# A change to a kernel

A Trainium2 kernel in raw Bass for eight cores. Each change is traced through the code before it is run; then its result is given, and at the end why.

## The inputs

From the reference program:

~~~python
kernel_name = 'mk_seq_preln_d1_jaxref_1024_4d04ab'
def setup_inputs(seed: int = 0):
    np.random.seed(seed)
    _w = jnp.asarray
    def _L0_attn_setup():
        import jax, jax.numpy as jnp
        import numpy as np
        B, S, D = (2, 2048, 1024)
        H = 16
        DH = D // H
        key = jax.random.key(seed)
        k1, k2, k3, k4 = jax.random.split(key, 4)
        scale = 0.02
        x = jax.random.normal(k1, (B, S, D), dtype=jnp.float32)
        W_query = jax.random.normal(k2, (D, D), dtype=jnp.float32) * scale
        W_key = jax.random.normal(k3, (D, D), dtype=jnp.float32) * scale
        W_value = jax.random.normal(k4, (D, D), dtype=jnp.float32) * scale
        return {'x': x, 'W_query': W_query, 'W_key': W_key, 'W_value': W_value}
    _L0_attn_in = _L0_attn_setup()
    def _L0_ffn_setup():
        import jax, jax.numpy as jnp
        import numpy as np
        B, S, D_MODEL, D_HIDDEN = (4, 2048, 1024, 4096)
        def act_quant(x):
            scale = 127.0 / jnp.clip(jnp.max(jnp.abs(x), axis=-1, keepdims=True), 1e-05)
            return jnp.clip(jnp.round(x * scale), -128, 127) / scale
        def weight_quant(w):
            scale = 1.0 / jnp.clip(jnp.mean(jnp.abs(w)), 1e-05)
            return jnp.clip(jnp.round(w * scale), -1, 1) / scale
        def bit_linear(x, w):
            xq = x + jax.lax.stop_gradient(act_quant(x) - x)
            wq = w + jax.lax.stop_gradient(weight_quant(w) - w)
            return jnp.einsum('bsd,hd->bsh', xq, wq)
        def depthwise_conv1d(x_bcl, w, b):
            y = jax.lax.conv_general_dilated(x_bcl, w, window_strides=(1,), padding=[(1, 1)], dimension_numbers=('NCH', 'OIH', 'NCH'), feature_group_count=x_bcl.shape[1])
            return y + b[None, :, None]
        key = jax.random.key(seed)
        ks = jax.random.split(key, 5)
        lim1 = 1.0 / np.sqrt(D_MODEL)
        lim2 = 1.0 / np.sqrt(D_HIDDEN)
        limc = 1.0 / np.sqrt(3.0)
        return {'x': jax.random.normal(ks[0], (B, S, D_MODEL), dtype=jnp.float32), 'w1': jax.random.uniform(ks[1], (D_HIDDEN, D_MODEL), jnp.float32, -lim1, lim1), 'conv_w': jax.random.uniform(ks[2], (D_HIDDEN, 1, 3), jnp.float32, -limc, limc), 'conv_b': jax.random.uniform(ks[3], (D_HIDDEN,), jnp.float32, -limc, limc), 'w2': jax.random.uniform(ks[4], (D_MODEL, D_HIDDEN), jnp.float32, -lim2, lim2)}
    _L0_ffn_in = _L0_ffn_setup()
    _d = {
        "L0_attn_x": _L0_attn_in["x"],
        "L0_attn_W_query": _L0_attn_in["W_query"],
        "L0_attn_W_key": _L0_attn_in["W_key"],
        "L0_attn_W_value": _L0_attn_in["W_value"],
        "L0_ffn_w1": _L0_ffn_in["w1"],
        "L0_ffn_conv_w": _L0_ffn_in["conv_w"],
        "L0_ffn_conv_b": _L0_ffn_in["conv_b"],
        "L0_ffn_w2": _L0_ffn_in["w2"],
    }
    _x0 = _d["L0_attn_x"]
    _d["L0_attn_x"] = jax.random.normal(jax.random.fold_in(jax.random.key(seed), 1), (8, 2048, 1024), dtype=_x0.dtype)
    del _x0
    return _d
~~~

## The kernel

This version passes the check below. Parts that the changes do not touch are left out, as marked.

~~~python
from contextlib import ExitStack
import numpy as np
import concourse.bass as bass
import concourse.mybir as mybir
from concourse.bass_utils import run_bass_kernel_spmd
F32 = mybir.dt.float32
BF16 = mybir.dt.bfloat16
F16 = mybir.dt.float16
F8 = mybir.dt.float8e4
I16 = mybir.dt.int16
AF = mybir.ActivationFunctionType
ALU = mybir.AluOpType
AX = mybir.AxisListType
S = 2048
D = 1024
H = 16
DH = 64
HID = 4096
NCORES = 8
NT = S // 128
GRP = 256
NGRP = S // GRP
VW = DH + 1
QD = 4 * GRP
HR = 12
NP = 8
RP = 8
PM = 3
def unit(t, kind, kc=None):
    at = {"full": ((0, kc, 512),), "a": ((0, 4 * t, 512),),
          "b": ((0, 4 * t + 1, 384), (384, 4 * t + 3, 128)),
          "c": ((256, 4 * t + 2, 256),)}[kind]
    return kind, at
def units_of(t):
    if t == 0:
        return [unit(t, k) for k in "abc"]
    full = [unit(t, "full", kc) for kc in range(4 * t)]
    place = {1: 4, 2: 6, 3: 4}[t]
    seq = full[:1] + [unit(t, "a"), unit(t, "b")] + full[1:]
    return seq[:place] + [unit(t, "c")] + seq[place:]
UNITS = [(t, i) + u for t in range(4) for i, u in enumerate(units_of(t))]
UN = len(UNITS)
NU = NP * UN
FIRST = [n for n, (t, i, kind, at) in enumerate(UNITS) if i == 0]
LAST = FIRST[1:] + [UN]
def unit_of(u):
    hp, s = divmod(u, UN)
    return (hp,) + UNITS[s]
def masked_before(u):
    hp, s = divmod(u, UN)
    return 12 * hp + sum(kind != "full" for t, i, kind, at in UNITS[:s])
def value_slot(u):
    hp, t, i, kind, at = unit_of(u)
    if t == 1:
        return u - i + 6 + i // 2
    return u - i + 5 + i // 2 if i < 4 else u + 3
def units_valued_in(slot):
    return [u for u in range(max(0, slot - 6), min(NU, slot - 2))
            if value_slot(u) == slot]
def build_program():
    nc = bass.Bass("TRN2", target_bir_lowering=False)
    x_h = nc.dram_tensor("x", [S, D], F32, kind="ExternalInput").ap()
    wqk_h = nc.dram_tensor("wqk", [NP, 2, 128, D], F32, kind="ExternalInput").ap()
    wv_h = nc.dram_tensor("wv", [D, D], F32, kind="ExternalInput").ap()
    w1q_h = nc.dram_tensor("w1q", [8, 128, HID], F32, kind="ExternalInput").ap()
    w2p_h = nc.dram_tensor("w2p", [128, 32 * D], F32, kind="ExternalInput").ap()
    convw_h = nc.dram_tensor("convw", [128, 96], F32, kind="ExternalInput").ap()
    convb_h = nc.dram_tensor("convb", [128, 32], F32, kind="ExternalInput").ap()
    idbf_h = nc.dram_tensor("idbf", [128, 128], BF16, kind="ExternalInput").ap()
    idf_h = nc.dram_tensor("idf", [128, 128], F32, kind="ExternalInput").ap()
    mask_h = nc.dram_tensor("mask", [128, 128], BF16, kind="ExternalInput").ap()
    negm_h = nc.dram_tensor("negm", [128, 128], BF16, kind="ExternalInput").ap()
    part32_h = nc.dram_tensor("part32", [128, 128], BF16, kind="ExternalInput").ap()
    onesf_h = nc.dram_tensor("onesf", [128, 128], F32, kind="ExternalInput").ap()
    out_h = nc.dram_tensor("out", [S, D], F32, kind="ExternalOutput").ap()
    x1scr = nc.dram_tensor("x1scr", [S, D], F32, kind="Internal").ap()
    t1scr = nc.dram_tensor("t1scr", [8, 128, HID], F8, kind="Internal").ap()
    t2scr = nc.dram_tensor("t2scr", [128, 32 * D], F8, kind="Internal").ap()
    es = ExitStack()
    with es:
        def sem(name):
            return es.enter_context(nc.semaphore(name))
        def sb(name, shape, dt, at=es):
            return at.enter_context(nc.sbuf_tensor(name, shape, dt))
        def ps(name, shape, dt, at=es):
            return at.enter_context(nc.psum_tensor(name, shape, dt))
# ... lines 87 to 122 left out
        v_epi = sem("v_epi")
        g_x1 = sem("g_x1")
# ... lines 125 to 143 left out
        a_tB = sem("a_tB")
        v_tap = sem("v_tap")
# ... lines 146 to 157 left out
        v_own = sem("v_own")
# ... lines 159 to 201 left out
        PT = sb("PT", [128, RP * 1024], BF16, esA2)
        ctx = sb("ctx", [128, 2 * 512], F32, esA2)
        psS = [ps(f"psS{i}", [128, 1024], F32, esA2) for i in range(2)]
        psPV = ps("psPV", [128, 1024], F32, esA2)
# ... lines 206 to 229 left out
        psM = [ps(f"psM{i}", [128, 512], F32, esB) for i in range(4)]
        psO = [ps(f"psO{i}", [128, 512], F32, esB) for i in range(2)]
        esB.close()
        block = es.enter_context(nc.Block())
        BEFORE = {7: 0, 9: 2, 12: 5, 14: 7}
        ASIDE = {8: 1, 10: 3, 11: 4, 13: 6, 15: 8}
        NASIDE = len(ASIDE)
        HALVES = []
# ... lines 238 to 240 left out
        HALVES = HALVES[:110]
        NSTEP = 64
        MAGIC = 12582912.0
        def wbuf_slot(n):
            return wbuf[:, (n % 2) * 2048:(n % 2 + 1) * 2048]
        def wbuf_landed(e, n):
            e.wait_ge(d_wb[n % 2], 16 * (n // 2 + 1))
        def stepped(e, k):
            if k in ASIDE.values():
                e.wait_ge(a_ws, sum(n <= k for n in ASIDE.values()))
            else:
                e.wait_ge(v_ws, k + 1 - sum(n < k for n in ASIDE.values()))
        def wv_quarter(n):
            return wvst[:, 2 * n * D:2 * (n + 1) * D]
        def t8s_slot(i):
            return t8s[:, (i % 2) * 2048:(i % 2 + 1) * 2048]
        def x1_tile(st):
            return x1[:, D * st:D * (st + 1)]
        def q_chunk(c):
            return (qkE, qkO)[c // 4 % 2][:, 512 * (c % 4):512 * (c % 4 + 1)]
        def k_chunk(c):
            at = S + 512 * (c % 4)
            return (qkE, qkO)[c // 4 % 2][:, at:at + 512]
        def pt_unit(u):
            return PT[:, (u % RP) * 1024:(u % RP + 1) * 1024]
        def batch(i):
            return [0, 1, 2] if i == 0 else [
                st for st in (2 * i + 1, 2 * i + 2) if st < NT]
        def tokens(e, st):
            if st < 5:
                e.wait_ge(g_x1, 4 * (NP - 1) + st // 4 + 1)
                return x1_tile(st)
            e.wait_ge(d_x1t[st % 4], 16 * ((st - 5) // 4 + 1))
            return x1t[:, (st % 4) * D:(st % 4 + 1) * D]
        def lcol(i, k, n):
            at = 48 * (i % 2) + 3 * k
            return lnc[:, at:at + n]
        def pcol(i, k, n):
            if i < 2:
                return lcol(i, k, n)
            at = 384 + 48 * (i % 2) + 3 * k
            return psD[:, at:at + n]
        def hs_quad(q):
            return hs[:, (q % HR) * QD:(q % HR + 1) * QD]
        def tb_quad(q):
            return tb[:, (q % 2) * QD:(q % 2 + 1) * QD]
        def hq_of(g):
            return (hqa, hqb)[g % 2]
        SCALED = {2: (0, 1), 3: (2,), 4: (3, 4), 5: (5,), 6: (6,), 7: (7,)}
        ROUNDED = {3: (0, 1), 4: (2,), 5: (3, 4), 6: (5,), 7: (6,)}
        TAKEN = (1, 3)
        MAXED = (1, 2)
        LASTQ = 8 * (NGRP - 1)
        def value_bank(n):
            return (psV[0], psV[1], psV[2], psK, psQK, psN)[n] if n < 6 \
                else psV[n % 3]
        def attention_over(e):
            e.wait_ge(t_pv, NU)
            e.wait_ge(a_exp, NU)
            e.wait_ge(v_ws, NSTEP - NASIDE)
            e.wait_ge(v_fin, 4)
            e.wait_ge(d_wo[0], 16 * 16)
            e.wait_ge(d_wo[1], 16 * 16)
        def x1_spilled(e):
            for t in range(4):
                e.wait_ge(d_x1s[t], 16)
        @block.sync
        def _(e):
            def load_x(st):
                e.dma_start(out=x1_tile(st), in_=x_h[128 * st:128 * (st + 1), :]
                            ).then_inc(d_x[st], 16)
            def load_wv(n):
                e.dma_start(
                    out=wv_quarter(n).rearrange("p (c d) -> p c d", d=D),
                    in_=wv_h[256 * n:256 * (n + 1), :]
                    .rearrange("(c p) d -> p c d", p=128)
                ).then_inc(d_wv[n], 16)
            def load_w(k):
                if k >= 2:
                    stepped(e, k - 2)
                i = k % 16
                if k // 16 in (1, 3):
                    src = w2p_h[:, 2048 * i:2048 * (i + 1)]
                else:
                    src = w1q_h[i // 2, :, 2048 * (i % 2):2048 * (i % 2 + 1)]
                e.dma_start(out=wbuf_slot(k), in_=src).then_inc(d_wb[k % 2], 16)
# ... lines 327 to 337 left out
            def store_t(i):
                stepped(e, 32 + i)
                if i < 16:
                    dst = t1scr[i // 2, :, 2048 * (i % 2):2048 * (i % 2 + 1)]
                else:
                    dst = t2scr[:, 2048 * (i - 16):2048 * (i - 15)]
                e.dma_start(out=dst, in_=t8s_slot(i)).then_inc(d_wo[i % 2], 16)
            def load_w1(q):
                if q >= 3:
                    e.wait_ge(t_mm1, 4 * (q - 2))
                e.dma_start(
                    out=w1b[:, (q % 3) * 4096:(q % 3 + 1) * 4096],
                    in_=t1scr[q % 8]
                ).then_inc(d_w1[q % 3], 16)
# ... lines 352 to 368 left out
            attention_over(e)
            def load_x1t(st):
                if st >= 9:
                    e.wait_ge(a_xqf, st - 6)
                e.dma_start(out=x1t[:, (st % 4) * D:(st % 4 + 1) * D],
                            in_=x1scr[128 * st:128 * (st + 1), :]
                            ).then_inc(d_x1t[st % 4], 16)
            def load_x1g(u):
                if u >= 2:
                    e.wait_ge(d_out[u % 2], 16 * (u // 2))
                e.dma_start(out=x1g[:, (u % 2) * D:(u % 2 + 1) * D],
                            in_=x1scr[128 * u:128 * (u + 1), :]
                            ).then_inc(d_x1g[u % 2], 16)
            def store_out(u):
                e.wait_ge(v_epi2, 2 * (u + 1))
                e.dma_start(out=out_h[128 * u:128 * (u + 1), :],
                            in_=x1g[:, (u % 2) * D:(u % 2 + 1) * D]
                            ).then_inc(d_out[u % 2], 16)
            for G in range(NGRP + 2):
                for b in range(8):
                    q = 8 * G + b + 2
                    if 3 <= q < 8 * NGRP:
                        load_w1(q)
                    if b == 1 and G >= 3:
                        store_out(2 * (G - 3) + 1)
                    if b == 2 and 3 <= G <= 9:
                        load_x1g(2 * (G - 3) + 3)
                    if b == 5 and G >= 2:
                        store_out(2 * (G - 2))
                    if b == 6 and 2 <= G <= 8:
                        load_x1g(2 * (G - 2) + 2)
                    if b in (5, 6) and 9 <= 2 * G + b + 2 < NT:
                        load_x1t(2 * G + b + 2)
                    if G == 0 and b == 2:
                        e.wait_ge(d_x1s[1], 16)
                        e.wait_ge(d_x1s[2], 16)
                        load_x1t(5)
                        load_x1t(6)
                    if G == 0 and b in (6, 7):
                        load_x1t(b + 1)
                    if G == 1 and b in (4, 5):
                        load_x1g(b - 4)
                    if 8 * G + b in (4, 6, 8, 10):
                        x1_spilled(e)
                        e.wait_ge(a_xqf, 2)
                        q4 = 4 * G + b // 2 - 2
                        e.dma_start(
                            out=w2T[:, 8 * q4 * D:8 * (q4 + 1) * D],
                            in_=t2scr[:, 8 * q4 * D:8 * (q4 + 1) * D]
                        ).then_inc(d_w2, 16)
            store_out(2 * NGRP - 1)
            e.wait_ge(d_out[0], 16 * NGRP)
            e.wait_ge(d_out[1], 16 * NGRP)
        @block.gpsimd
        def _(e):
            def load_wqk(hp, w):
                if 2 * hp + w >= 1:
                    e.wait_ge(g_wqk, 2 * hp + w)
                e.dma_start(out=wqkst[:], in_=wqk_h[hp, w]).then_inc(d_wqk, 16)
            def cast_wqk(hp, w):
                if hp >= 2:
                    e.wait_ge(t_qk, 8 * (hp - 1))
                e.wait_ge(d_wqk, 16 * (2 * hp + w + 1))
                at = ((hp % 2) * 2 + w) * D
                e.tensor_copy(wqkb[:, at:at + 512], wqkst[:, 0:512])
                e.tensor_copy(wqkb[:, at + 512:at + 1024],
                              wqkst[:, 512:1024]).then_inc(g_wqk, 1)
            def square(c, w):
                if c >= 2:
                    e.wait_ge(t_nrm, 2 * (c - 2) + w + 1)
                at = 1024 * w + 512 * (c % 2)
                if w == 0:
                    e.wait_ge(v_q, c + 1)
                    src = q_chunk(c)
                else:
                    e.wait_ge(a_k, c + 1)
                    src = k_chunk(c)
                e.tensor_tensor(sqb[:, at:at + 512], src, src,
                                ALU.mult).then_inc(g_sq, 1)
            own = 0
            def norm_product(c):
# ... lines 450 to 456 left out
                if t == 0:
                    e.tensor_tensor(prod, low, qn[:, at:at + 1], ALU.mult
                                    ).then_inc(g_prod, 1)
                else:
                    before = (kn if t == 1 else kmin)[:, at - 1:at]
                    e.wait_ge(g_own, own)
# ... lines 463 to 467 left out
            def place_bias(d):
                e.wait_ge(a_c, d + 1)
                if d >= 4:
                    e.wait_ge(a_exp, UN * (d // 2 - 2) + LAST[2 * (d % 2) + 1])
                at = 2 * (d % 4)
                e.tensor_scalar(nbias[:, at:at + 2], smalls[:, 26:28], -4.0,
                                -80.0, ALU.mult, ALU.max).then_inc(g_bias, 1)
            def mask_unit(u):
                hp, t, i, kind, at = unit_of(u)
                e.wait_ge(a_exp, u + 1)
                sl = pt_unit(u).rearrange("p (h w) -> p h w", w=512)
                for n, (x0, kc, width) in enumerate(at):
                    part = sl[:, :, x0:x0 + 128]
                    inst = e.tensor_tensor(
                        part, part,
                        maskt[:].unsqueeze(1).to_broadcast([128, 2, 128]),
                        ALU.mult)
                inst.then_inc(g_mask, 1)
            def add_ctx(hp, t):
                it = 4 * hp + t
                e.wait_ge(v_epi, it + 1)
                xsl = x1[:, 4 * t * D:(4 * t + 4) * D].rearrange(
                    "p (m d) -> p m d", d=D)
                for m in range(4):
                    xm = xsl[:, m, 128 * hp:128 * (hp + 1)]
                    inst = e.tensor_tensor(
                        xm, xm, ctx[:, 512 * (it % 2) + 128 * m:
                                    512 * (it % 2) + 128 * (m + 1)], ALU.add)
                inst.then_inc(g_x1, 1)
            def spill_x1(t):
                e.wait_ge(g_x1, 4 * (NP - 1) + t + 1)
                e.dma_start(
                    out=x1scr[512 * t:512 * (t + 1), :]
                    .rearrange("(m p) d -> p m d", p=128),
                    in_=x1[:, 4 * t * D:(4 * t + 4) * D].rearrange(
                        "p (m d) -> p m d", d=D)).then_inc(d_x1s[t], 16)
            def round_first(st):
                e.wait_ge(v_lnc, 1)
                e.wait_ge(g_x1, 4 * (NP - 1) + 1)
                e.wait_ge(t_sc, UN * (NP - 1))
                e.wait_ge(t_nrm, 8 * NP)
                if st >= 1:
                    e.wait_ge(g_xqs, st)
                e.tensor_scalar(xqf[:, (st % 2) * D:(st % 2 + 1) * D],
                                x1_tile(st), lcol(0, 8, 3)[:, st:st + 1],
                                lcol(0, 9, 3)[:, st:st + 1],
                                ALU.mult, ALU.add).then_inc(g_xqf, 1)
# ... lines 515 to 528 left out
            def place_guards():
                e.wait_ge(t_qk, 8 * NP)
                ap = xqT[:].rearrange("p (c s) -> p c s", s=S + 2)
                e.memset(ap[:, :, 0:1], 0.0)
                e.memset(ap[:, :, S + 1:S + 2], 0.0).then_inc(g_guard, 1)
            def cast_wv(n):
                e.wait_ge(d_wv[n], 16)
                if n == 0:
                    e.tensor_copy(Wvb[:, 0:D], wvst[:, 0:D])
                at = (2 * n + 1) * D
                e.tensor_copy(Wvb[:, at:at + D],
                              wvst[:, at:at + D]).then_inc(g_wv, 1)
# ... lines 541 to 610 left out
            def add_taps(q):
                for j in range(4):
                    part = slice(GRP * j, GRP * (j + 1))
                    e.wait_ge(v_tap, 4 * q + j + 1)
                    e.wait_ge(a_tB, 4 * q + j + 1)
                    e.tensor_tensor(hs_quad(q)[:, part], hs_quad(q)[:, part],
                                    tb_quad(q)[:, part],
                                    ALU.add).then_inc(g_add, 1)
            def scale_h(q):
                at = (q // 8 % 2) * GRP
                e.wait_ge(a_srow, q // 8 + 1)
                for j in range(4):
                    part = hs_quad(q)[:, GRP * j:GRP * (j + 1)]
                    inst = e.tensor_tensor(part, part, srow[:, at:at + GRP],
                                           ALU.mult)
                inst.then_inc(g_mul, 1)
# ... lines 627 to 642 left out
        def _(e):
            def turn_ln(st):
                e.wait_ge(a_ln, st + 1)
                if st >= 2:
                    e.wait_ge(v_lnT, st - 1)
                for c in range(8):
                    at = (st % 2) * D + 128 * c
                    inst = e.transpose(psTr[st % 2][:, 128 * c:128 * (c + 1)],
                                       lnst[:, at:at + 128], idbf[:])
                inst.then_inc(t_lntr, 1)
            def value_part(st, nh, part, parts):
                each = 8 // parts
                n = 2 * st + nh
# ... lines 656 to 669 left out
            def values(st):
                e.wait_ge(v_lnT, st + 1)
                value_part(st, 0, 0, 1)
                if st == 3:
                    turn_ln(4)
                value_part(st, 1, 0, 1)
            def values_quarter(n, sts):
                e.wait_ge(g_wv, n + 1)
                if 1 <= n <= 2:
                    e.wait_ge(a_wv, n)
                if n == 3:
                    e.wait_ge(v_wv, 1)
                for st in sts:
                    e.wait_ge(v_lnT, st + 1)
                    value_part(st, 0, n, 4)
                    value_part(st, 1, n, 4)
            def project(c, w, part, parts, bank):
                hp = c // 4
                if part == 0:
# ... lines 689 to 706 left out
            def norms(c, w):
# ... lines 708 to 714 left out
                if (c, w) in ((11, 0), (19, 0)):
                    e.wait_ge(v_fin, 2 if c == 11 else 4)
                bank = psQK if c >= 4 and w == 0 else psN
                at = 1024 * w + 512 * (c % 2)
                e.matmul(bank[:], part32[:], sqb[:, at:at + 512], start=True,
                         stop=True).then_inc(t_nrm, 1)
            def weight_sum(f):
                e.wait_ge(v_q, 12 if f == 0 else 20)
                e.wait_ge(v_fin, 2 * f + 1)
                e.matmul(psQK[:, 0:1], onesf[:], smalls[:, 30:31],
                         start=True, stop=True).then_inc(t_fin, 1)
# ... lines 726 to 750 left out
            def context(u):
                hp, t, i, kind, at = unit_of(u)
                if i == 0 and 4 * hp + t >= 1:
                    e.wait_ge(v_epi, 4 * hp + t)
                if kind != "full" and hp < PM:
                    e.wait_ge(g_mask, masked_before(u) + 1)
# ... lines 757 to 771 left out
            def filler(s):
                if s == 0:
                    e.wait_ge(v_nrm, 8 * NP - 1)
                if s == 9:
                    e.wait_ge(v_nrm, 8 * NP)
                e.matmul((psQK, psN)[s >= 9][:], idbf[:], vaug[:, 0:512],
                         start=True, stop=True, skip_group_check=True)
# ... lines 779 to 851 left out
                    if k == 7:
                        norms(c, 0)
                if hp == NP - 1:
                    filler(s)
                    if s in (29, 32, 35):
                        transpose_xq((s - 29) // 3)
            e.wait_ge(a_exp, NU)
            def first(q):
                e.wait_ge(d_w1[q % 3], 16 * (q // 3 + 1))
                if q % 8 == 0:
                    e.wait_ge(v_xqT, 3)
                    if q >= 8:
                        e.wait_ge(a_xqT, min(2 * (q // 8), NT - 3))
                for j in range(4):
                    n = 4 * q + j
                    if n >= 4:
                        e.wait_ge(a_tB, n - 3)
                        e.wait_ge(v_tap, n - 3)
                    for kc in range(8):
                        at = (q % 3) * 4096 + 512 * kc + 128 * j
                        x0 = (S + 2) * kc + GRP * (q // 8)
                        inst = e.matmul(psM[j][:, 0:GRP + 2],
                                        w1b[:, at:at + 128],
                                        xqT[:, x0:x0 + GRP + 2],
                                        start=(kc == 0), stop=(kc == 7))
                    inst.then_inc(t_mm1, 1)
            def second(g, b):
                m, n, half = b // 4, (b // 2) % 2, b % 2
                o = 4 * g + 2 * m + n
                if half == 0:
                    e.wait_ge(v_hq, 8 * g + 4)
                    if o >= 2:
                        e.wait_ge(v_epi2, o - 1)
                else:
                    e.wait_ge(v_hq, 8 * g + 8)
                for kc in range(16 * half, 16 * half + 16):
                    at = GRP * kc + 128 * m
                    inst = e.matmul(psO[n][:], hq_of(g)[:, at:at + 128],
                                    w2T[:, D * kc + 512 * n:
                                        D * kc + 512 * (n + 1)],
# ... lines 892 to 894 left out
            def turn_max(g):
                at = (g % 2) * GRP
                e.wait_ge(v_max, 8 * (g + 1))
                if g >= 1:
                    e.wait_ge(a_srow, g)
                e.wait_ge(a_xqT, min(2 * g + 2, NT - 3))
                e.transpose(psNb[:, 0:128], amf[:, at:at + 128], idf[:])
                e.transpose(psNb[:, 128:256], amf[:, at + 128:at + 256],
                            idf[:]).then_inc(t_amx, 1)
            def spread_scale(g):
                e.wait_ge(v_dg, g + 1)
                e.matmul(psNb[:, 256:512], onesf[:], dg[:], start=True,
                         stop=True).then_inc(t_bc, 1)
# ... lines 908 to 925 left out
        def _(e):
            own = 0
            def norm1(st):
# ... lines 929 to 931 left out
                e.activation(out=lnA[:, a + 4:a + 5], in_=lnA[:, a + 2:a + 3],
                             func=AF.Ln).then_inc(a_own, 1)
                own += 1
                e.wait_ge(a_own, own)
                e.activation(out=lnA[:, a + 5:a + 6], in_=lnA[:, a + 4:a + 5],
                             func=AF.Exp, scale=-0.5).then_inc(a_own, 1)
                own += 1
                e.wait_ge(a_own, own)
# ... lines 940 to 950 left out
            def cast_wv(n):
                e.wait_ge(d_wv[n], 16)
                e.activation(out=Wvb[:, 2 * n * D:(2 * n + 1) * D],
                             in_=wvst[:, 2 * n * D:(2 * n + 1) * D],
                             func=AF.Identity).then_inc(a_wv, 1)
            def weight_sums(k):
                wbuf_landed(e, k)
                for n in range(2):
                    wsl = wbuf_slot(k)[:, 1024 * n:1024 * (n + 1)]
                    at = 32 + 2 * k + n
                    inst = e.activation(out=wsl, in_=wsl, func=AF.Abs,
                                        accum_out=smalls[:, at:at + 1])
                inst.then_inc(a_ws, 1)
            def bound_root(d):
                nonlocal own
                at = 16 + 2 * (d % 4)
                e.wait_ge(g_prod, 2 * (d + 1))
                e.activation(out=smalls[:, 24:26], in_=smalls[:, at:at + 2],
                             func=AF.Ln).then_inc(a_own, 1)
                own += 1
                e.wait_ge(a_own, own)
                if d >= 1:
                    e.wait_ge(g_bias, d)
                e.activation(out=smalls[:, 26:28], in_=smalls[:, 24:26],
                             func=AF.Exp, scale=0.5).then_inc(a_c, 1)
            def place_v(st):
                n = 2 * st + 1
                e.wait_ge(t_v, n + 1)
                at = (st * H + 8) * VW
                e.activation(
                    out=vaug[:, at:at + 8 * VW].rearrange(
                        "p (h w) -> p h w", w=VW)[:, :, 0:DH],
                    in_=value_bank(n)[:].rearrange("p (h w) -> p h w", w=DH),
                    func=AF.Identity).then_inc(a_v, 1)
            def rstd2(i):
                nonlocal own
                n = len(batch(i))
                e.wait_ge(v_eps2, i + 1)
                e.activation(out=lcol(i, 5, n), in_=lcol(i, 4, n),
                             func=AF.Ln).then_inc(a_own, 1)
                own += 1
                e.wait_ge(a_own, own)
                e.activation(out=lcol(i, 6, n), in_=lcol(i, 5, n), func=AF.Exp,
                             scale=-0.5).then_inc(a_rstd2, 1)
            def round_xq(i, j):
                st = batch(i)[j]
                e.wait_ge(v_lnc, i + 1)
                xs = tokens(e, st)
                if st >= 2:
                    e.wait_ge(g_xqs, st - 1)
                e.activation(out=xqf[:, (st % 2) * D:(st % 2 + 1) * D],
                             in_=xs, func=AF.Identity, scale=lcol(i, 8, 3)[:, j:j + 1],
                             bias=lcol(i, 9, 3)[:, j:j + 1]).then_inc(a_xqf, 1)
            def place_xqT(st):
                e.wait_ge(t_xqtr, st + 1)
                e.activation(
                    out=xqT[:].rearrange("p (c s) -> p c s", s=S + 2)[
                        :, :, 1 + 128 * st:1 + 128 * (st + 1)],
                    in_=psTb[:].rearrange("p (c w) -> p c w", w=128),
                    func=AF.Identity).then_inc(a_xqT, 1)
            def place_k(c, bank):
                e.wait_ge(t_qk, 2 * c + 2)
                e.activation(out=k_chunk(c), in_=bank[:],
                             func=AF.Identity).then_inc(a_k, 1)
            def exponent(u):
                hp, t, i, kind, at = unit_of(u)
# ... lines 1017 to 1022 left out
                e.activation(
                    out=pt_unit(u).rearrange("p (h w) -> p h w", w=512)[
                        :, :, at[0][0]:512],
                    in_=psS[u % 2][:].rearrange("p (h w) -> p h w", w=512)[
                        :, :, at[0][0]:512],
                    func=AF.Exp, scale=0.125,
                    bias=nbias[:, it % 8:it % 8 + 1]).then_inc(a_exp, 1)
            norm1(0)
# ... lines 1031 to 1037 left out
            for st in range(NT):
# ... lines 1039 to 1043 left out
                if st == 4 or st % 4 == 3 and st > 3:
                    place_k(0 if st == 4 else st // 4, psK)
                if st in ASIDE:
                    weight_sums(ASIDE[st])
                if st == 15:
                    bound_root(0)
            for slot in range(NU):
# ... lines 1051 to 1058 left out
                if hp == NP - 1:
                    if s == 22:
                        rstd2(0)
                    if s == 34:
                        rstd2(1)
            attention_over(e)
            e.wait_ge(d_conv, 32)
            def taps(q):
                if q >= HR:
                    e.wait_ge(v_hq, q - HR + 1)
                if q >= 2:
                    e.wait_ge(g_add, 4 * (q - 1))
                for j in range(4):
                    hh = 4 * (q % 8) + j
                    e.wait_ge(t_mm1, 4 * q + j + 1)
                    e.activation(out=hs_quad(q)[:, GRP * j:GRP * (j + 1)],
                                 in_=psM[j][:, 2:GRP + 2], func=AF.Identity,
                                 scale=convw[:, 3 * hh + 2:3 * hh + 3],
                                 bias=convb[:, hh:hh + 1])
                    e.activation(out=tb_quad(q)[:, GRP * j:GRP * (j + 1)],
                                 in_=psM[j][:, 0:GRP], func=AF.Identity,
                                 scale=convw[:, 3 * hh:3 * hh + 1]
                                 ).then_inc(a_tB, 1)
            def silu(q):
                e.wait_ge(g_add, 4 * (q + 1))
                e.activation(out=hs_quad(q), in_=hs_quad(q),
                             func=AF.Silu).then_inc(a_silu, 1)
            def place_srow(g):
                e.wait_ge(t_bc, g + 1)
                if g >= 2:
                    e.wait_ge(g_mul, 8 * (g - 1))
                e.activation(out=srow[:, (g % 2) * GRP:(g % 2 + 1) * GRP],
                             in_=psNb[:, 256:512],
                             func=AF.Identity).then_inc(a_srow, 1)
            for G in range(NGRP + 1):
                for b in range(8):
                    if b == TAKEN[G > 0] + 3 and G < 7:
                        place_xqT(2 * G + 3)
                    if b == TAKEN[G > 0] + 4 and G < 6:
                        place_xqT(2 * G + 4)
                    if G < NGRP:
                        taps(8 * G + b)
                    if 1 <= 8 * G + b <= 8 * NGRP:
                        silu(8 * G + b - 1)
                    if b == MAXED[G == NGRP] + 1 and G >= 1:
                        place_srow(G - 1)
                    if b == 1 and 1 <= G < 7:
                        rstd2(G + 1)
                    if b == TAKEN[G > 0] and G < 7:
                        round_xq(G + 1, 0)
                    if b == TAKEN[G > 0] + 1 and G < 6:
                        round_xq(G + 1, 1)
        @block.vector
        def _(e):
            own = 0
            def done(inst):
                nonlocal own
                inst.then_inc(v_own, 1)
                own += 1
            def settled():
                e.wait_ge(v_own, own)
            def moments(st):
# ... lines 1121 to 1134 left out
            def cast_wv(n):
                e.wait_ge(d_wv[n], 16)
                e.tensor_copy(Wvb[:, 2 * n * D:(2 * n + 1) * D],
                              wvst[:, 2 * n * D:(2 * n + 1) * D]
                              ).then_inc(v_wv, 1)
            def place_ln(st):
                e.wait_ge(t_lntr, st + 1)
                e.tensor_copy(
                    ln1T[:].rearrange("p (c s) -> p c s", s=S)[
                        :, :, 128 * st:128 * (st + 1)],
                    psTr[st % 2][:].rearrange("p (c w) -> p c w", w=128)
                ).then_inc(v_lnT, 1)
            def place_v(st):
                n = 2 * st
                e.wait_ge(t_v, n + 1)
                at = st * H * VW
                e.tensor_copy(
                    vaug[:, at:at + 8 * VW].rearrange(
                        "p (h w) -> p h w", w=VW)[:, :, 0:DH],
                    value_bank(n)[:].rearrange("p (h w) -> p h w", w=DH)
                ).then_inc(v_v, 1)
            def place_q(c):
                e.wait_ge(t_qk, 2 * c + 1)
                e.tensor_copy(q_chunk(c), psQK[:]).then_inc(v_q, 1)
            def largest_norm(c, w):
                e.wait_ge(t_nrm, 2 * c + w + 1)
                bank = psQK if c >= 4 and w == 0 else psN
                to = (qn, kn)[w][:, c % 8:c % 8 + 1]
                e.tensor_reduce(to, bank[:], AX.X, ALU.max, negate=True
                                ).then_inc(v_nrm, 1)
            def normalize_ctx(it):
# ... lines 1166 to 1170 left out
                if it >= 1:
                    e.wait_ge(v_epi, it)
                done(e.reciprocal(recb[:].rearrange("p (h m) -> p h m", m=4),
                                  pv[:, :, :, DH]))
                settled()
                if it >= 2:
                    e.wait_ge(g_x1, it - 1)
                cx = ctx[:, 512 * (it % 2):512 * (it % 2 + 1)].rearrange(
                    "p (m h d) -> p h m d", h=2, d=DH)
                e.tensor_tensor(
                    cx, pv[:, :, :, 0:DH],
                    recb[:].rearrange("p (h m) -> p h m", m=4).unsqueeze(
                        3).to_broadcast([128, 2, 4, DH]),
                    ALU.mult).then_inc(v_epi, 1)
            def weight_half(k, n):
                wsl = wbuf_slot(k)[:, 1024 * n:1024 * (n + 1)]
# ... lines 1187 to 1209 left out
            def sum_columns(f):
                stepped(e, 16 * f + 15)
                e.wait_ge(a_ws, NASIDE)
                if f == 1:
                    e.wait_ge(t_fin, 1)
                e.tensor_reduce(smalls[:, 30:31],
                                smalls[:, 32 + 32 * f:64 + 32 * f], AX.X,
                                ALU.add).then_inc(v_fin, 1)
            def mean_weight(f):
                scol = 8 + 2 * f
                e.wait_ge(t_fin, f + 1)
                done(e.tensor_scalar(smalls[:, scol + 1:scol + 2], psQK[:, 0:1],
                                     1.0 / float(D * HID), 1e-5, ALU.mult,
                                     ALU.max))
                settled()
                e.reciprocal(smalls[:, scol:scol + 1],
                             smalls[:, scol + 1:scol + 2]).then_inc(v_fin, 1)
            def place_xqT(st):
                e.wait_ge(t_xqtr, st + 1)
                e.tensor_copy(
                    xqT[:].rearrange("p (c s) -> p c s", s=S + 2)[
                        :, :, 1 + 128 * st:1 + 128 * (st + 1)],
                    psTb[:].rearrange("p (c w) -> p c w", w=128)
                ).then_inc(v_xqT, 1)
            def moments2(i, j):
                xs = tokens(e, batch(i)[j])
                e.bn_stats(bn6b[:, 12 * j:12 * j + 6], xs[:, 0:512])
                done(e.bn_stats(bn6b[:, 12 * j + 6:12 * j + 12], xs[:, 512:1024]))
                settled()
                mv = lnc[:, 48 * (i % 2) + 2 * j:48 * (i % 2) + 2 * j + 2]
                done(e.bn_aggr(mv, bn6b[:, 12 * j:12 * j + 12]))
            def largest(i, j):
                xs = tokens(e, batch(i)[j])
                done(e.tensor_reduce(pcol(i, 2, 3)[:, j:j + 1], xs, AX.X,
                                     ALU.max))
            def smallest(i, j):
                xs = tokens(e, batch(i)[j])
                done(e.tensor_reduce(pcol(i, 3, 3)[:, j:j + 1], xs, AX.X,
                                     ALU.max, negate=True))
            def mean_of(i, n):
                at = 48 * (i % 2)
                return lnc[:, at:at + 2 * n].rearrange(
                    "p (n k) -> p n k", k=2)[:, :, 0]
            def var_of(i, n):
                at = 48 * (i % 2)
                return lnc[:, at:at + 2 * n].rearrange(
                    "p (n k) -> p n k", k=2)[:, :, 1]
            def variance(i):
                n = len(batch(i))
                settled()
                e.tensor_scalar_add(lcol(i, 4, n), var_of(i, n),
                                    1e-5).then_inc(v_eps2, 1)
# ... lines 1262 to 1325 left out
            for slot in range(NU + 8):
# ... lines 1327 to 1351 left out
                if hp == NP - 1:
                    if s in (9, 14, 18):
                        moments2(0, (9, 14, 18).index(s))
                    if s in (10, 15, 19):
                        largest(0, (10, 15, 19).index(s))
                    if s in (11, 17, 21):
                        smallest(0, (11, 17, 21).index(s))
                    if s == 21:
                        variance(0)
                    if s == 25:
                        factors(0)
                    if s in (26, 31):
                        moments2(1, (26, 31).index(s))
                    if s in (27, 32):
                        largest(1, (27, 32).index(s))
                    if s in (28, 33):
                        smallest(1, (28, 33).index(s))
                    if s == 33:
                        variance(1)
                    if s in (30, 33):
                        place_xqT((s - 30) // 3)
                if slot == NU:
                    place_xqT(2)
                    factors(1)
                for h in range(HALVES.count(slot)):
                    n = HALVES.index(slot) + h
                    weight_half(9 + n // 2, n % 2)
            attention_over(e)
            e.wait_ge(d_conv, 32)
            def taps(q, js):
                for j in js:
                    hh = 4 * (q % 8) + j
                    sl = hs_quad(q)[:, GRP * j:GRP * (j + 1)]
                    e.wait_ge(a_tB, 4 * q + j + 1)
                    e.scalar_tensor_tensor(
                        sl, psM[j][:, 1:GRP + 1],
                        convw[:, 3 * hh + 1:3 * hh + 2], sl, ALU.mult,
                        ALU.add).then_inc(v_tap, 1)
            def widen_max(q):
                at = (q // 8 % 2) * GRP
                top = amf[:, at:at + GRP]
                e.wait_ge(a_silu, q + 1)
                rows = hs_quad(q).rearrange("p (c s) -> p s c", c=4)
                if q % 8 == 0:
                    if q >= 16:
                        e.wait_ge(t_amx, q // 8 - 1)
                    e.tensor_reduce(top, rows, AX.X, ALU.max,
                                    apply_absolute_value=True
                                    ).then_inc(v_max, 1)
                else:
                    e.wait_ge(v_max, q)
                    done(e.tensor_reduce(psD[:, 0:GRP], rows, AX.X, ALU.max,
                                         apply_absolute_value=True))
                    settled()
                    e.tensor_tensor(top, psD[:, 0:GRP], top, ALU.max
                                    ).then_inc(v_max, 1)
            def token_scale(g):
# ... lines 1409 to 1427 left out
            def scale_last(q):
                e.wait_ge(a_srow, NGRP)
                quad = hs_quad(q).rearrange("p (j s) -> p j s", s=GRP)
                done(e.tensor_tensor(
                    quad, quad, psNb[:, 256:512].unsqueeze(1).to_broadcast(
                        [128, 4, GRP]), ALU.mult))
            def round_h(q):
                g, b = divmod(q, 8)
                if q < LASTQ:
                    e.wait_ge(g_mul, q + 1)
                elif b % 2 == 0:
                    e.wait_ge(g_mul, LASTQ + b // 2 + 1)
                else:
                    settled()
                if q == 0:
# ... lines 1443 to 1448 left out
            def add_out(o):
                u, n = divmod(o, 2)
                g, m = divmod(u, 2)
                xsl = x1g[:, (u % 2) * D + 512 * n:(u % 2) * D + 512 * (n + 1)]
                dq = 2 * (g % 4) + m
                e.wait_ge(t_mm2, o + 1)
                e.wait_ge(d_x1g[u % 2], 16 * (u // 2 + 1))
                e.wait_ge(v_deq, g + 1)
                e.scalar_tensor_tensor(xsl, psO[n][:], amc[:, dq:dq + 1], xsl,
                                       ALU.mult, ALU.add).then_inc(v_epi2, 1)
            done(e.tensor_copy(psD[:, 256:384], idf[:]))
            settled()
            for G in range(NGRP + 2):
                for b in range(8):
                    if G < NGRP:
                        taps(8 * G + b, (0,))
                    if G < 6:
                        if b == 4:
                            moments2(G + 2, 0)
                        if b == 5:
                            largest(G + 2, 0)
                        if b == 6:
                            smallest(G + 2, 0)
                        if b == 7 and G < 5:
                            moments2(G + 2, 1)
                    if 1 <= G < 7:
                        if b == 0 and G < 6:
                            largest(G + 1, 1)
                        if b == 1 and G < 6:
                            smallest(G + 1, 1)
                        if b == 0:
                            variance(G + 1)
                    if G < NGRP:
                        taps(8 * G + b, (1,))
                    if b == 0 and G >= 3:
                        add_out(4 * (G - 3) + 3)
                    if b in (2, 4, 6) and G >= 2:
                        add_out(4 * (G - 2) + b // 2 - 1)
                    if G < NGRP:
                        taps(8 * G + b, (2, 3))
                    if b == 0 and 2 <= G <= NGRP:
# ... lines 1490 to 1496 left out
                    if 1 <= G < NGRP:
                        for k in ROUNDED.get(b, ()):
                            round_h(8 * (G - 1) + k)
                    if G == NGRP and 3 <= b < 7:
# ... lines 1501 to 1507 left out
_PROG_CACHE = {}
def _get_program():
    if 0 not in _PROG_CACHE:
        _PROG_CACHE[0] = build_program()
    return _PROG_CACHE[0]
# ... lines 1513 to 1550 left out
def kernel(L0_attn_x, L0_attn_W_query, L0_attn_W_key, L0_attn_W_value,
           L0_ffn_w1, L0_ffn_conv_w, L0_ffn_conv_b, L0_ffn_w2):
    in_maps = make_inputs(L0_attn_x, L0_attn_W_query, L0_attn_W_key,
                          L0_attn_W_value, L0_ffn_w1, L0_ffn_conv_w,
                          L0_ffn_conv_b, L0_ffn_w2)
    nc = _get_program()
    res = run_bass_kernel_spmd(nc, in_maps, core_ids=list(range(NCORES)))
    out = np.stack([np.asarray(r["out"]) for r in res.results], axis=0)
    return out.astype(np.float32)
~~~

## The check

Each version is built for the chip and then run in the instruction-level simulator with its race detector on. The run must end, and the outputs must be finite and agree with the reference within bounds. A version can fail by a data race, a semaphore race, a deadlock, NaN or inf, wrong values, a read of memory that it has not written, or a refusal by the build. The simulator fills memory that was never written with NaN and refuses most reads of bytes that still belong to an earlier tile. The race detector takes semaphore waits and drains, with what follows from them, as order. Queue order serves between TensorE's matmuls and transposes, except in the row-tile case below; on another engine it does not order a compute instruction's write after an earlier compute instruction's read, whatever the distance. It also counts as data races, when nothing orders them, two engines on one PSUM bank and 32-partition quadrant, reads included; two matmuls from different row tiles of one tiling mode into one bank and quadrant; and two Pool instructions in which different Q7 cores both read or both write the same 16 partitions, the cores being counted from each operand's start partition. A wait on an engine's compute instruction covers its earlier compute instructions. Most reads of SBUF or PSUM bytes last written under another tensor's name are refused, padding included.

## Change 1, to the kernel above

~~~diff
--- before.py
+++ after.py
@@ -290,10 +290,17 @@
         ROUNDED = {3: (0, 1), 4: (2,), 5: (3, 4), 6: (5,), 7: (6,)}
         TAKEN = (1, 3)
         MAXED = (1, 2)
+        EARLY = {1: ((0, 2, 0),), 2: ((1, 2, 0), (2, 2, 0)), 3: ((0, 2, 1),),
+                 4: ((1, 2, 1), (2, 2, 1)), 5: ((0, 3, 0),),
+                 6: ((1, 3, 0), (2, 3, 0)),
+                 7: ((0, 3, 1), (1, 3, 1), (2, 3, 1))}
         LASTQ = 8 * (NGRP - 1)
+        SIX = 64
         def value_bank(n):
             return (psV[0], psV[1], psV[2], psK, psQK, psN)[n] if n < 6 \
                 else psV[n % 3]
+        def hidden(n):
+            return (psM + psO)[n % 6] if n < SIX else psM[n % 4]
         def attention_over(e):
             e.wait_ge(t_pv, NU)
             e.wait_ge(a_exp, NU)
@@ -399,13 +406,13 @@
                         load_x1g(2 * (G - 2) + 2)
                     if b in (5, 6) and 9 <= 2 * G + b + 2 < NT:
                         load_x1t(2 * G + b + 2)
-                    if G == 0 and b == 2:
+                    if G == 0 and b in (0, 2):
+                        e.wait_ge(v_epi, 4 * NP)
+                        e.wait_ge(g_x1, 4 * NP)
                         e.wait_ge(d_x1s[1], 16)
                         e.wait_ge(d_x1s[2], 16)
-                        load_x1t(5)
-                        load_x1t(6)
-                    if G == 0 and b in (6, 7):
-                        load_x1t(b + 1)
+                        load_x1t(b + 5)
+                        load_x1t(b + 6)
                     if G == 1 and b in (4, 5):
                         load_x1g(b - 4)
                     if 8 * G + b in (4, 6, 8, 10):
@@ -864,13 +871,16 @@
                         e.wait_ge(a_xqT, min(2 * (q // 8), NT - 3))
                 for j in range(4):
                     n = 4 * q + j
-                    if n >= 4:
-                        e.wait_ge(a_tB, n - 3)
-                        e.wait_ge(v_tap, n - 3)
+                    if n == 4:
+                        e.wait_ge(v_epi, 4 * NP)
+                    before = n - 6 if n < SIX else n - 4
+                    if before >= 0:
+                        e.wait_ge(a_tB, before + 1)
+                        e.wait_ge(v_tap, before + 1)
                     for kc in range(8):
                         at = (q % 3) * 4096 + 512 * kc + 128 * j
                         x0 = (S + 2) * kc + GRP * (q // 8)
-                        inst = e.matmul(psM[j][:, 0:GRP + 2],
+                        inst = e.matmul(hidden(n)[:, 0:GRP + 2],
                                         w1b[:, at:at + 128],
                                         xqT[:, x0:x0 + GRP + 2],
                                         start=(kc == 0), stop=(kc == 7))
@@ -1072,11 +1082,13 @@
                     hh = 4 * (q % 8) + j
                     e.wait_ge(t_mm1, 4 * q + j + 1)
                     e.activation(out=hs_quad(q)[:, GRP * j:GRP * (j + 1)],
-                                 in_=psM[j][:, 2:GRP + 2], func=AF.Identity,
+                                 in_=hidden(4 * q + j)[:, 2:GRP + 2],
+                                 func=AF.Identity,
                                  scale=convw[:, 3 * hh + 2:3 * hh + 3],
                                  bias=convb[:, hh:hh + 1])
                     e.activation(out=tb_quad(q)[:, GRP * j:GRP * (j + 1)],
-                                 in_=psM[j][:, 0:GRP], func=AF.Identity,
+                                 in_=hidden(4 * q + j)[:, 0:GRP],
+                                 func=AF.Identity,
                                  scale=convw[:, 3 * hh:3 * hh + 1]
                                  ).then_inc(a_tB, 1)
             def silu(q):
@@ -1102,7 +1114,10 @@
                         silu(8 * G + b - 1)
                     if b == MAXED[G == NGRP] + 1 and G >= 1:
                         place_srow(G - 1)
-                    if b == 1 and 1 <= G < 7:
+                    if b == 1 and G == 1:
+                        rstd2(2)
+                        rstd2(3)
+                    if b == 1 and 3 <= G < 7:
                         rstd2(G + 1)
                     if b == TAKEN[G > 0] and G < 7:
                         round_xq(G + 1, 0)
@@ -1384,7 +1399,7 @@
                     sl = hs_quad(q)[:, GRP * j:GRP * (j + 1)]
                     e.wait_ge(a_tB, 4 * q + j + 1)
                     e.scalar_tensor_tensor(
-                        sl, psM[j][:, 1:GRP + 1],
+                        sl, hidden(4 * q + j)[:, 1:GRP + 1],
                         convw[:, 3 * hh + 1:3 * hh + 2], sl, ALU.mult,
                         ALU.add).then_inc(v_tap, 1)
             def widen_max(q):
@@ -1462,7 +1477,12 @@
                 for b in range(8):
                     if G < NGRP:
                         taps(8 * G + b, (0,))
-                    if G < 6:
+                    if G == 0:
+                        for part, i, j in EARLY.get(b, ()):
+                            (moments2, largest, smallest)[part](i, j)
+                        if b == 6:
+                            variance(2)
+                    if 2 <= G < 6:
                         if b == 4:
                             moments2(G + 2, 0)
                         if b == 5:
@@ -1471,7 +1491,9 @@
                             smallest(G + 2, 0)
                         if b == 7 and G < 5:
                             moments2(G + 2, 1)
-                    if 1 <= G < 7:
+                    if G == 1 and b == 0:
+                        variance(3)
+                    if 3 <= G < 7:
                         if b == 0 and G < 6:
                             largest(G + 1, 1)
                         if b == 1 and G < 6:
~~~

### Trace

1. Hunks in order.
 - Constants: adds `EARLY`, `SIX = 64` and `hidden(n)`, which cycles psM[0..3], psO[0..1] for n < 64 and psM[n % 4] afterwards.
 - Sync: x1t loads 5, 6 move to G=0 b=0 and 7, 8 to b=2, with new waits on v_epi and g_x1.
 - Tensor `first`: target bank and release waits.
 - Scalar `taps`: reads `hidden(4 * q + j)`.
 - Scalar: rstd2(2) and rstd2(3) both at G=1 b=1; the rest from G=3.
 - Vector `taps`: the same bank change.
 - Vector: statistics of batches 2 and 3 through `EARLY`, variance(2) at G=0 b=6, variance(3) at G=1 b=0.

2. Bank rotation. n=0..3 use psM[0..3], n=4 psO[0], n=5 psO[1], n=6 psM[0]. For n=6, `before` = 0, so a_tB >= 1 and v_tap >= 1, which is the last use of psM[0]. A middle case: n=40 goes to index 4, psO[0]; before=34, and 34 % 6 = 4. The wait is for 35 increments of each. Scalar increments a_tB on its second read of the bank and Vector increments v_tap once per n, in order n (`(0,)`, `(1,)`, `(2, 3)`). The release is exact.

3. Is the seam at 64 right? n=64 goes to psM[0], before=60, and 60 % 6 = 0. n=65, 66, 67 go to psM[1..3], with 61, 62, 63 at indices 1, 2, 3. n=68 waits on 64. Every reuse follows the right predecessor.

4. First use of the psM and psO banks. psM appears to take psS's place, and the loop is preceded by `e.wait_ge(a_exp, NU)`. psO appears to take psPV's place, whose last reader is normalize_ctx(31). `if n == 4: e.wait_ge(v_epi, 4 * NP)` waits for 32, and v_epi gains one for each of 32 iterations. n=5 follows on the same queue. The alias order of these names is in lines partly left out, but allocation sizes (4 + 2 banks on each side) match, so the wait fits.

5. Does anything read unwritten PSUM? The matmul writes columns 0:258 with start at kc=0; reads are 2:258, 0:256 and 1:257. `second` later writes the full 512 columns with its own start. 258 fp32 fit one bank. Names of writer and reader agree.

6. Handover of psO to `second`. The last hidden uses are n=58 (psO[0]) and n=59 (psO[1]), both q=14. `second(0, 0)` waits only `v_hq >= 4`, with no v_epi2 wait for o < 2. v_hq 4 comes from round_h(3), placed by ROUNDED at G=1 b=5, after taps of q=13 at most. So v_hq alone does not release n=58. The last waits of first(15) reach n=63, before=57, which does not cover 58 either. The cover must come from first(16): n=67 waits a_tB >= 64 and v_tap >= 64.

7. Where is second(0, 0) issued? add_out(0) is at G=2 b=2 and add_out(1) at G=2 b=4, so second(0, 0) and second(0, 1) belong to G=2 b=0 and b=1. The tensor loop itself is left out. If first(16) stands ahead of second(0, 0) in that step, as the seam at exactly 64 presumes, its waits cover 58 and 59. If it stands behind, psO[0] would be written while n=58 may still be read. The printed lines do not show a fault; this remains the weakest point.

8. x1t loads: source rows. Tiles 5, 6, 7 lie in spill 1 and tile 8 in spill 2. Both d_x1s[1] and d_x1s[2] are waited for before each pair. Slots are 1, 2, 3, 0; the first count of each d_x1t semaphore is 16, and `tokens` asks (st-5)//4+1 = 1 for all four. st=9 in slot 1 waits a_xqf >= 3, which is round_xq of tile 5, itself after the factors of batch 2 and hence after the early reads.

9. x1t loads: destination. Loads 5 and 6 lose the t_mm1 waits of load_w1(3) and load_w1(4); loads 7 and 8 lose x1_spilled and a_xqf >= 2 from b=4. What x1t overlays is in left-out lines. attention_over covers PT and wbuf; the added `e.wait_ge(v_epi, 4 * NP)` and `e.wait_ge(g_x1, 4 * NP)` cover the last write and the last read of ctx. Loads 7 and 8 still follow t_mm1 >= 8. An overlay of x1 tiles of spill 0 or 3 cannot be excluded from print, and nothing printed shows one.

10. Deadlock from the earlier sync wait? g_x1 = 32 needs normalize_ctx(31) on Vector and add_ctx on Pool, both attention work that asks nothing of these loads. Vector waits for tile 5 at b=1, loaded at sync b=0. Tile 7 is needed at Vector b=5; sync reaches it after t_mm1 >= 8, meaning first(1), which needs taps n=0 and 1 from Vector b=0. No cycle.

11. Coverage of statistics. EARLY gives moments, largest and smallest for (2,0), (2,1), (3,0), (3,1): twelve calls in all. The loop with `2 <= G < 6` gives batches 4 to 7, j=0, and `3 <= G < 7` gives j=1 for 4 to 6 and variance 4 to 7. None is lost or doubled.

12. Shared columns. lnc has two halves by parity, so batch 3 moments at G=0 overwrite batch 1's mean and variance. factors(1) runs at slot NU on Vector, earlier. Queue order alone would not do for a write after a read, but moments2(3, 0) calls `settled()` after its own bn_stats, whose count covers all earlier Vector instructions. Scalar's round_xq(1, j) reads k=8, 9, while mean/variance are k=0, 1 and variance writes k=4. No overlap. pcol puts batch 2 at psD 384 on and batch 3 at 432 on; the widest end is below 480, and widen_max uses 0:256.

13. bn6b reuse. moments2(3, 0) rewrites columns 0:12 read by bn_aggr of (2,0); the settled() in moments2(2, 1) lies between. For j=1, the settled() of moments2(3, 0) at b=5 lies between. Closed.

14. rstd2 pair. v_eps2 becomes 3 at G=0 b=6 and 4 at G=1 b=0. Scalar at G=1 b=1 waits 3, then 4. Vector reaches variance(3) after taps(8, (0,)), whose a_tB came from Scalar's b=0. Factors(2) needs a_rstd2 = 3; its call is left out, but variance(3) sits exactly where variance(2) stood, ahead of it. Rewriting lcol(3, 5) and lcol(3, 6) follows v_eps2 >= 4, which Vector gives after factors(1). No loop of waits.

15. Banks under two engines. Scalar reads hidden(n), Vector only after a_tB n+1, while Scalar is on the next bank and Tensor on banks already released. The Trainium skill's PSUM page makes any two engines on one bank and quadrant a collision, reads included; these waits keep them apart.

16. Weighing. No certain fault appears. The riskiest new access is second(0, 0) writing psO[0] after hidden n=58, closed by first(16)'s wait v_tap >= 61 and up if it precedes on the Tensor queue; next is x1t's overlay, closed by the g_x1 wait. The forecast is a pass, with a data race as the alternative.

Verdict before the run: it passes the check (chance of passing: 75 in 100).

### Result

The version passed the check. It also gave the right result on a Trainium2 chip.

## Why change 1 passed

A near version failed with a data race:

~~~text
PsumBankConflict: PSUM bank conflict (core 0): DVE READ(psPV) and the earlier PE WRITE(psO0) both use PSUM bank 6, partitions 0-31, and nothing orders them: the earlier instruction is PE instruction #4033 and engine DVE is only synchronized with PE instructions through #3998.
Prior Instruction I-7459 :  PE Matmult out=[dt.float32@psO0_set:[[512, 128], [1, 258]]] in=[dt.bfloat16@xqT_set+4100:[[16400, 128], [1, 258]], dt.float8e4@w1b_set+5120:[[12288, 128], [1, 128]]] start_tensor_calc=False stop_tensor_calc=False tile_size=(128, 128) tile_position=(0, 0) 
[cut]
~~~

From that version to this one:

~~~diff
--- before.py
+++ after.py
@@ -872,4 +872,6 @@
                 for j in range(4):
                     n = 4 * q + j
+                    if n == 4:
+                        e.wait_ge(v_epi, 4 * NP)
                     before = n - 6 if n < SIX else n - 4
                     if before >= 0:
~~~

The riskiest spot is the first use of psO as a hidden bank. `hidden(4)` is psO[0], written in `first(1)` with `before` = -2, so neither a_tB nor v_tap is waited for. The line that keeps it right is `if n == 4: e.wait_ge(v_epi, 4 * NP)`: v_epi reaches 32 only when the last normalize_ctx has finished reading psPV.

The near version lacks exactly those two lines, and its message shows the result. The named PE write to psO0 uses w1b offset 5120 = 4096 + 512·2 and xqT offset 4100 = 2050·2, so kc=2, j=0 and q is 1, 4 or 7. The writes of q=4 and q=7 wait for v_tap, which Vector raises only after its psPV reads, so it is q=1: n = 4. It meets a DVE read of psPV in bank 6, and DVE is synchronized with PE only through #3998, not #4033. The printed waits of `context` ask v_epi for at most 31, which leaves the last psPV read uncovered.

The deciding rule comes from the message and the PSUM skill page: two engines on one bank and quadrant collide unless ordered. In the original kernel psO was written only by `second`, behind `e.wait_ge(v_hq, 8 * g + 4)`. The later reuses hold because each `before` names the bank's previous n, across n = 64 too.

The trace in hindsight. Step 4 decided it: it took psO to lie over psPV and closed that with `e.wait_ge(v_epi, 4 * NP)`; the near version's message confirms the overlay (bank 6) and shows the line is needed. Step 16 ranked another access as riskiest, `second(0, 0)` on psO[0] after n=58. Steps 6 and 7 rested on the left-out tensor loop, and step 9 on the left-out placing of x1t; step 14 rested on the unprinted call of factors. The pass settles for the simulator that the order of first(16) and second(0, 0) and the x1t overlay are sound. The chip run gave the right result.

To carry over. When a later phase starts using a PSUM tensor earlier than before, find which earlier tensor shares its bank and check that the first write waits for that tensor's last reader, because the first write of a bank in the new rotation has no reuse wait of its own.
